# A change to a kernel

A Trainium2 kernel in raw Bass. Each change is traced through the code before it is run; then its result is given, and at the end why.

## The inputs

From the reference program:

~~~python
kernel_name = 'mk_seq_postln_d1_jaxref_r4_6d01df'
~~~

The reference program's inputs, by name, type and shape:

~~~text
L0_attn_x: float32 [16, 512, 256]
L0_attn_Wq: float32 [256, 256]
L0_attn_bq: float32 [256]
L0_attn_Wk: float32 [256, 256]
L0_attn_bk: float32 [256]
L0_attn_Wv: float32 [256, 256]
L0_attn_bv: float32 [256]
L0_attn_Wo: float32 [256, 256]
L0_attn_bo: float32 [256]
L0_ffn_wqkv: float32 [2, 256, 1536]
L0_ffn_q_scale: float32 [2, 64]
L0_ffn_k_scale: float32 [2, 64]
L0_ffn_wo: float32 [2, 512, 256]
L0_ffn_ln_g: float32 [2, 256]
L0_ffn_ln_b: float32 [2, 256]
L0_ffn_w1: float32 [2, 256, 1364]
L0_ffn_b1: float32 [2, 1364]
L0_ffn_w2: float32 [2, 682, 256]
L0_ffn_b2: float32 [2, 256]
~~~

## The kernel

This version passes the check below. Parts that the changes do not touch are left out, as marked.

~~~python
from contextlib import ExitStack
import numpy as np
import concourse.bass as bass
from concourse import mybir
F32 = mybir.dt.float32
F32R = mybir.dt.float32r
BF16 = mybir.dt.bfloat16
ACT = mybir.ActivationFunctionType
ALU = mybir.AluOpType
AX = mybir.AxisListType
P = 128
SEQS, SEQ, CH = 16, 512, 256
TILES = SEQ // P
CT = CH // P
# ... lines 15 to 19 left out
def need(engine, sem, value):
    if not (isinstance(value, int) and value <= 0):
        engine.wait_ge(sem, value)
def lagged(n, u, lag, steps):
    return (n, 0, u - lag) if u >= lag else (n - 1, 1, u - lag + steps)
def exists(n):
    return not isinstance(n, int) or 0 <= n < SEQS
def less_at_of(ready_at, u):
# ... lines 28 to 34 stand in the diff
        return ctx.enter_context(nc.semaphore("a_" + name))
    def bank(name, shape=(P, 512)):
        return ctx.enter_context(nc.psum_tensor("a_" + name, list(shape), F32))
    wq, wk, wv, wo = (sb(n, [P, CT, CH]) for n in ("wq", "wk", "wv", "wo"))
# ... lines 39 to 55 left out
    oT = [sb(f"oT{i}", [P, CT, P]) for i in range(2)]
    resid = [sb(f"r{i}", [P, CH]) for i in range(2)]
    stats, carrier, mv = sb("stats", [P, 6]), sb("carrier", [P, 1]), [sb(f"mv{i}", [P, 2]) for i in range(2)]
    vareps, rstd, shift = ([sb(f"{n}{i}", [P, 1]) for i in range(2)] for n in ("ve", "rs", "sh"))
    normed = [sb(f"n{i}", [P, CH]) for i in range(2)]
    S = bank("S", (P, HEADS, P))
# ... lines 62 to 93 left out
    s_oT = sem("oT")
# ... lines 95 to 104 left out
    READY_AT = tuple(at[1] for at in QK_AT)
# ... lines 106 to 123 left out
    def parts_at(u):
        first = [(i, part) for i in range(4) if u == READY_AT[i] + 1 for part in range(2)]
        last = [(i, 2) for i in range(4) if u == READY_AT[i] + 2]
        return first[:1] + last + first[1:]
# ... lines 128 to 135 left out
    def _(sp):
# ... lines 137 to 139 left out
        def load_rows(n, qt):
            need(sp, s_r, TILES * n + qt - 1)
# ... lines 142 to 155 left out
        sp.dma_start(bo_row[:], w["bo"].unsqueeze(0)).then_inc(s_w, 16)
# ... lines 157 to 188 left out
    def _(pool):
        def sum_heads(n, u):
            U = UNITS * n + u
            e = probs[u % NE]
            need(pool, s_zt, 2 * U)
            pool.wait_ge(s_exp, 4 * U + 4)
            nc.gpsimd.tensor_tensor(z8[:], e[:, 0:8], e[:, 8:16], ALU.add).then_inc(s_zt, 1)
            pool.wait_ge(s_zt, 2 * U + 1)
            need(pool, s_z, U - 3)
            nc.gpsimd.tensor_tensor(z4[u % 4][:], z8[:, 0:4], z8[:, 4:8], ALU.add).then_inc(s_zt, 1)
        def normalise(n, u):
            e = probs[u % NE][:, DVE_HEADS:]
            pool.wait_ge(s_zi, UNITS * n + u + 1)
            nc.gpsimd.tensor_tensor(e, e, zinv[u % 2][:].unsqueeze(1).to_broadcast([P, HEADS - DVE_HEADS, P]),
                                    ALU.mult).then_inc(s_pp, 1)
        def rstd_of(n, qt):
            m = TILES * n + qt
            pool.wait_ge(s_st, 3 * m + 3)
            need(pool, s_n, m - 1)
            nc.gpsimd.tensor_tensor(rstd[qt % 2][:], vareps[qt % 2][:], half[:, 0:1], ALU.pow).then_inc(s_rs, 1)
# ... lines 209 to 223 left out
    def _(act):
        def evacuate_xT(n):
            for ct in range(CT):
                act.wait_ge(s_pt, 8 * n + ct + 1)
                nc.scalar.activation(xT[:, ct], B[ct][:], ACT.Copy).then_inc(s_xT, 1)
# ... lines 229 to 236 left out
        def ln_of_z(n, u):
            U = UNITS * n + u
            act.wait_ge(s_z, U + 1)
            need(act, s_zp, U)
            nc.scalar.activation(ln_z[:], Z, ACT.Ln, scale=1.0 / Z_SCALE).then_inc(s_lz, 1)
            act.wait_ge(s_lz, U + 1)
            need(act, s_pp, U - 1)
            nc.scalar.activation(zinv[u % 2][:], ln_z[:], ACT.Exp, scale=-1.0).then_inc(s_zi, 1)
        def zinv_to_psum(n, u):
            U = UNITS * n + u
            need(act, s_av, U)
            nc.scalar.activation(ZI, ln_z[:], ACT.Exp, scale=-1.0).then_inc(s_zp, 1)
        nc.scalar.preload_act_table_set("natural_log_exp_and_others")
# ... lines 250 to 253 left out
        def normalise_rows(nn, qt):
            m = TILES * nn + qt
            act.wait_ge(s_sh, m + 1)
            need(act, s_out[qt % 2], 16 * (2 * nn + qt // 2))
            nc.scalar.activation(normed[qt % 2][:], resid[qt % 2][:], ACT.Identity, bias=shift[qt % 2][:, 0:1],
                                 scale=rstd[qt % 2][:, 0:1]).then_inc(s_n, 1)
        def one(n, par, r):
            for u in units_of(n):
                if exists(n):
                    U = UNITS * n + u
                    need(act, s_av, U - NE + 1)
                    for b in range(4):
                        hs = slice(4 * b, 4 * b + 4)
                        act.wait_ge(s_sub, 4 * U + b + 1)
                        nc.scalar.activation(probs[u % NE][:, hs], S[:, hs], ACT.Exp, scale=HDIM ** -0.5).then_inc(s_exp, 1)
# ... lines 269 to 277 left out
                if uu % TILES == TILES - 1 and exists(nn):
                    qt = uu // TILES
                    act.wait_ge(s_av, UNITS * nn + uu + 1)
                    need(act, s_Y, TILES * nn + qt - 1)
                    nc.scalar.activation(oT[qt % 2][:], O[:, 0:CT], ACT.Copy, scale=1.0 / Z_SCALE).then_inc(s_oT, 1)
# ... lines 283 to 292 left out
    def _(dve):
        def evacuate_v(n, par, j):
            need(dve, s_av, UNITS * (n - 1))
# ... lines 296 to 298 left out
            for e in range(2):
                last = nc.vector.tensor_tensor(
                    v_pad[par][:, 2 * j:2 * j + 2, :, 48 * e:48 * e + HDIM], src[:, :, :, e],
                    bias[:, :, e].unsqueeze(1).to_broadcast([P, 2, HEADS // 2, HDIM]), ALU.add)
# ... lines 303 to 314 left out
        def one(n, par, r):
            for u in units_of(n):
                if exists(n):
                    U = UNITS * n + u
                    dve.wait_ge(s_S, 2 * U + 1)
                    need(dve, s_nm, U)
# ... lines 321 to 332 left out
                    need(dve, s_sub, 4 * U - 4)
# ... lines 334 to 337 left out
                if residual_now:
# ... lines 339 to 341 left out
                    need(dve, s_n, TILES * nr + qt - 1)
                    nc.vector.tensor_tensor(resid[qt % 2][:], Y, x_res[qt % 2][:], ALU.add).then_inc(s_r, 1)
                if exists(nn):
                    dve.wait_ge(s_zp, UNITS * nn + uu + 1)
                    e = probs[uu % NE][:, :DVE_HEADS]
                    nc.vector.tensor_tensor(e, e, ZI.unsqueeze(1).to_broadcast([P, DVE_HEADS, P]),
                                            ALU.mult).then_inc(s_p, 1)
                nn, back, uu = lagged(n, u, 8, UNITS)
                if uu % TILES == TILES - 1 and exists(nn):
# ... lines 351 to 353 left out
                    need(dve, s_n, m - 1)
                    nc.vector.tensor_scalar(shift[qt % 2][:], mv[qt % 2][:, 0:1], rstd[qt % 2][:, 0:1], -1.0,
                                            ALU.mult, ALU.mult).then_inc(s_sh, 1)
                nn, back, uu = lagged(n, u, 7, UNITS)
                if uu % TILES == TILES - 1 and exists(nn):
# ... lines 359 to 364 left out
                    nc.vector.tensor_scalar(vareps[qt % 2][:], mv[qt % 2][:, 1:2], EPS, None, ALU.add).then_inc(s_st, 1)
# ... lines 366 to 374 left out
    def _(pe):
        def piece_free(n, piece):
            if piece < 2:
                need(pe, s_vv, 2 * n - 1 + piece)
# ... lines 379 to 382 left out
        def transpose_x(n):
            for ct in range(CT):
                piece_free(n, ct)
                for t in range(TILES):
                    last = nc.tensor.transpose(B[ct][:, t * P:(t + 1) * P], x_tok[:, t, ct * P:(ct + 1) * P], ident[:])
                last.then_inc(s_pt, 1)
        def project_qk(n, i, k):
# ... lines 390 to 394 left out
            last = nc.tensor.matmul(B[ot][:], (wq, wk)[which][:, k, ot * P:(ot + 1) * P], xT[:, k],
                                    start=(k == 0), stop=(k == CT - 1), skip_group_check=True)
            if k == CT - 1:
                last.then_inc(s_pt, 1)
        def less_part(n, i, part):
            which, ot = divmod(i, CT)
            pe.wait_ge(s_part, part_count(n, i, part))
            nc.tensor.matmul(B[ot][:], minus_identb[:], parts[which][:, part, ot], start=False, stop=True,
                             skip_group_check=True).then_inc(s_less, 1)
        def project_v(n, tile, k):
# ... lines 405 to 407 left out
            last = nc.tensor.matmul(B[j][:, t * CH:(t + 1) * CH], xT[:, k, tile * P:(tile + 1) * P], wv[:, k],
                                    start=(k == 0), stop=(k == CT - 1), skip_group_check=True)
            if t == 1 and k == CT - 1:
                last.then_inc(s_pt, 1)
        def output(n, uu):
            qt = uu // TILES
            m = TILES * n + qt
            pe.wait_ge(s_oT, m + 1)
            nc.tensor.matmul(Y, ones_b[:], bo_rows[:], start=True, stop=False, skip_group_check=True)
            for k in range(CT):
                last = nc.tensor.matmul(Y, oT[qt % 2][:, k], wo[:, k], start=False, stop=(k == CT - 1),
                                        skip_group_check=True)
            last.then_inc(s_Y, 1)
        def scores_bank(n, par, r, u, b):
# ... lines 422 to 427 left out
            need(pe, s_exp, 4 * U - 3 + b)
# ... lines 429 to 434 left out
        def less_max(U, u):
            pe.wait_ge(s_nm, U + 1)
            for b in range(4):
                nc.tensor.matmul(S[:, 4 * b:4 * b + 4], identr[:],
                                 negmax[u % 2][:].unsqueeze(1).to_broadcast([P, 4, P]),
                                 start=False, stop=True, skip_group_check=True).then_inc(s_sub, 1)
        def times_v(nn, uu, pn, part):
            qt, kt = uu // TILES, uu % TILES
            t, e = divmod(part, 2)
            if part == 0:
                if kt == 0:
                    need(pe, s_oT, TILES * nn + qt)
# ... lines 447 to 451 left out
            for g in range(4):
                last = nc.tensor.matmul(
                    O[32 * g:32 * g + 32, t], v_pad[pn][:, kt, 4 * t + g, 32 * e:32 * e + 32],
                    probs[uu % NE][:, JH * t + 2 * g + e], start=(kt == 0 and t == 0 and e == 0),
                    stop=(kt == TILES - 1 and e == 1 and t == 1), tile_position=(0, 32 * g),
                    skip_group_check=True)
            if part == 3:
                last.then_inc(s_av, 1)
        def sum_z(nn, uu, pair):
            U = UNITS * nn + uu
            if pair == 0:
                need(pe, s_lz, U)
                pe.wait_ge(s_zt, 2 * U + 2)
            for j in (2 * pair, 2 * pair + 1):
                last = nc.tensor.matmul(Z, ident[:], z4[uu % 4][:, j], start=(j == 0), stop=(j == 3),
                                        skip_group_check=True)
# ... lines 468 to 526 left out
                            if V_AT[tile] == u:
                                project_v(n + 1, tile, k)
        sequences(pe, one)
def make_constants(nc, ctx):
    def sb(name, shape, dtype=F32):
# ... lines 532 to 555 stand in the diff
INNER = LHEADS * LDIM
HID = int(CH * 4 * 2 / 3)
CHUNKS = -(-HID // P)
HC = -(-HID // CHUNKS)
LAST = HID - (CHUNKS - 1) * HC
ALL_SEQS = LAYERS * SEQS
ALL_TILES = ALL_SEQS * TILES
MASKED = -1e30
PAIRS = INNER // P
IH = INNER // P
def layer_of(n):
    return n // SEQS
def load_layer(nc, ctx, tag):
    def sb(name, shape, dtype=F32):
        return ctx.enter_context(nc.sbuf_tensor(f"w{tag}_" + name, shape, dtype))
    return {"o": sb("o", [P, IH, CH]), "w2": sb("w2", [P, CHUNKS, CH]),
# ... lines 572 to 575 left out
    name, layer = SPLITS[j]
# ... lines 577 to 589 left out
def layers(nc, ctx, x_a, x_b, y_out, w, W, raw, consts):
    ident, half, identb = consts["ident"], consts["minus_half"], consts["identb"]
    def sb(name, shape, dtype=F32):
        return ctx.enter_context(nc.sbuf_tensor("b_" + name, shape, dtype))
    def sem(name):
        return ctx.enter_context(nc.semaphore("b_" + name))
    def bank(name, shape=(P, 512)):
        return ctx.enter_context(nc.psum_tensor("b_" + name, list(shape), F32))
    x_tok = [sb(f"x{i}", [P, TILES, CH]) for i in range(2)]
    x2 = [sb(f"x2{i}", [P, TILES, CH]) for i in range(2)]
    base_tab = sb("base_tab", [P, TILES, 4, LDIM])
    tab = [sb("tab0", [P, TILES, 4, LDIM]), base_tab]
# ... lines 602 to 607 stand in the diff
    w1 = sb("w1", [P, 2, CT, 2 * HID], F32R)
# ... lines 609 to 618 stand in the diff
    v = sb("v", [P, TILES, INNER])
    mx = sb("mx", [P, 4])
    nb = [sb(f"nb{i}", [P, 4]) for i in range(2)]
    probs = [sb(f"p{i}", [P, 4, 2 * P]) for i in range(2)]
# ... lines 623 to 629 stand in the diff
    mv, ve, rstd, shift = ([sb(f"{n}{i}", [P, 2]) for i in range(2)] for n in ("mv", "ve", "rstd", "shift"))
    hn = sb("hn", [P, CH])
    hnT = sb("hnT", [P, 2, CT, SEQ], F32R)
    hnT32 = sb("hnT32", [P, CT, P])
# ... lines 634 to 642 left out
    M = bank("M")
    F = [bank(f"F{i}", (P, 2, 2 * P)) for i in range(2)]
    s_w = sem("weights")
    s_c = sem("constants")
    s_tab = sem("tables")
    s_x = [sem(f"x_loaded{i}") for i in range(2)]
# ... lines 649 to 654 stand in the diff
    s_high, s_split = sem("weights_high"), sem("weights_split")
    s_q, s_k, s_v = sem("q"), sem("k"), sem("v")
    s_sq = sem("squares")
    s_ve = sem("v_evacuated")
    s_rot = sem("rot_products")
# ... lines 660 to 665 stand in the diff
    s_qkTe = sem("qkT_evacuated")
    s_qkTl = sem("qkT_low")
    s_S = sem("scores")
    s_mx = sem("row_max")
    s_nb = sem("exp_bias")
    s_pr = sem("probs")
    s_PT = sem("probs_transposed")
# ... lines 673 to 681 stand in the diff
    s_st = sem("ln_stats")
    s_rs = sem("ln_rstd")
    s_lsh = sem("ln_shift")
    s_hn = sem("ln_normed")
# ... lines 686 to 698 left out
    def split_weights(j):
        dst, cols = (wqkv, 3 * INNER) if SPLITS[j][0] == "wqkv" else (w1, 2 * HID)
        return raw[:, :, 0:cols], dst[:, HIGH], dst[:, LOW]
    def split_at(n, w_):
        return {(0, 2): 1, (SEQS - 1, 2): 2, (SEQS, 3): 3}.get((n, w_)) if isinstance(n, int) else None
# ... lines 704 to 708 left out
    def gated(engine, unit, n, w_, t):
# ... lines 710 to 712 left out
        cols = slice(t * P, (t + 1) * P)
        engine.wait_ge(s_ge, 2 * m + h + 1)
        engine.wait_ge(s_Fa, 3 * (TILES * m + 2 * h + 2))
        unit.tensor_tensor(a_sb[h][0:HC, 0:CHUNKS - 1, cols], a_sb[h][0:HC, 0:CHUNKS - 1, cols],
                           g_sb[h][0:HC, 0:CHUNKS - 1, cols], ALU.mult)
        unit.tensor_tensor(a_sb[h][0:LAST, CHUNKS - 1, cols], a_sb[h][0:LAST, CHUNKS - 1, cols],
                           g_sb[h][0:LAST, CHUNKS - 1, cols], ALU.mult).then_inc(s_um[t], 1)
    def tile_exists(t):
        return not isinstance(t, int) or 0 <= t < ALL_TILES
    def seq_exists(n):
        return not isinstance(n, int) or 0 <= n < ALL_SEQS
    def sequences(engine, one):
# ... lines 725 to 728 left out
        for layer, first, end in ((0, 4, SEQS - 2), (1, SEQS + 2, 2 * SEQS - 2)):
            with engine.Fori(0, (end - first) // 2) as i:
                for j in range(2):
                    one(2 * i + (first + j), j, i + first // 2, lambda d: layer)
# ... lines 733 to 737 left out
    def _(sp):
# ... lines 739 to 745 left out
        H = LDIM // 2
        for layer in range(LAYERS):
# ... lines 748 to 753 left out
        def one(n, par, r, layer):
            for w_ in range(TILES):
                T = TILES * n + w_
                j = {(0, 0): 1, (0, 3): 2, (SEQS - 1, 3): 3}.get((n, w_)) if isinstance(n, int) else None
# ... lines 758 to 761 left out
                if tile_exists(T - 1):
# ... lines 763 to 780 left out
                if w_ == (2 if isinstance(n, int) and n == SEQS + 1 else 1) and seq_exists(n + 1) and seq_exists(n):
                    need(sp, s_x2, TILES * n)
                    if isinstance(n, int) and SEQS <= n + 1 <= SEQS + 2:
# ... lines 784 to 792 left out
                if isinstance(n, int) and n == ALL_SEQS + 1 and w_ == 2:
# ... lines 794 to 797 left out
    @block.gpsimd
    def _(pool):
        def rotate(t):
            pool.wait_ge(s_rot, 2 * t + 1)
# ... lines 802 to 818 stand in the diff
            nc.gpsimd.affine_select(out=mask[i][:, 1 - i], in_=mask[i][:, 1 - i], compare_op=ALU.is_ge, fill=MASKED,
                                    base=0, pattern=[[1, P]], channel_multiplier=-1).then_inc(s_c, 1)
        rotate(0)
        norms(0, 0)
# ... lines 823 to 832 stand in the diff
                    rotate(T + 1)
                if tile_exists(T + 1):
                    norms(T + 1, (w_ + 1) % 2)
                if w_ % 2 == 0:
                    h, d, m = finished_half(n, w_)
                    if seq_exists(m) and layer(-d) == LAYERS - 1:
                        j = 2 * (m - SEQS) + h
                        pool.wait_ge(s_fs, 6 * j + 6)
                        nc.gpsimd.tensor_tensor(frstd[:, :, 0], fve[:, :, 0], half[:, 0:2], ALU.pow).then_inc(s_fr, 1)
                if tile_exists(T - 1):
                    p = (w_ + 1) % 2
                    pool.wait_ge(s_st, 4 * (T - 1) + 4)
                    need(pool, s_hn, T - 2)
                    nc.gpsimd.tensor_tensor(rstd[p][:, 0:1], ve[p][:, 0:1], half[:, 0:1], ALU.pow).then_inc(s_rs, 1)
                if w_ % 2 == 0:
                    gated(pool, nc.gpsimd, n, w_, 1)
                if isinstance(n, int) and n == ALL_SEQS + 1 and w_ == 2:
                    break
# ... lines 851 to 864 stand in the diff
                need(act, s_hnl, T - 2)
                for ct in range(CT):
# ... lines 867 to 873 stand in the diff
            for dst, src in ((hn[:, 0:P], x2[par2][:, w2_, 0:P]), (hn[:, P:CH], hs[:, w2_])):
                last = nc.scalar.activation(dst, src, ACT.Identity, bias=shift[p][:, 0:1], scale=rstd[p][:, 0:1])
            last.then_inc(s_hn, 1)
        def squares(t):
            act.wait_ge(s_q, t + 1)
            need(act, s_ss, 2 * t - 1)
# ... lines 880 to 885 stand in the diff
            nc.scalar.activation(v[:, w_], X[2][:], ACT.Copy).then_inc(s_ve, 1)
        def gate(T, i, w_, layer):
            c = 3 * (w_ % 2) + i
            rows = HC if c < CHUNKS - 1 else LAST
            act.wait_ge(s_F, 3 * (T - TILES) + i + 1)
            nc.scalar.activation(g_sb[w_ // 2][0:rows, c], F[i % 2][0:rows, 1], ACT.Identity,
                                 bias=W[layer(-1)]["b1"][0:rows, 1, c:c + 1]).then_inc(s_Fg, 1)
        def split_high(j):
            need(act, s_raw, 16 * j)
            if j == 2:
                act.wait_ge(s_v, TILES * SEQS)
            if j == 3:
                act.wait_ge(s_F, 3 * TILES * SEQS)
            src, high, _ = split_weights(j)
# ... lines 900 to 908 stand in the diff
                T = TILES * n + w_
                p = w_ % 2
                live, feed = tile_exists(T), seq_exists(n - 1)
                if tile_exists(T - 2):
                    layernorm(T - 2, p, (w_ - 2) % TILES, par if w_ >= 2 else 1 - par)
                if live:
                    act.wait_ge(s_qkT, 2 * T + 1)
                    nc.scalar.activation(qT[:, HIGH], X[0][:].rearrange("p (b q) -> p b q", q=P), ACT.Copy).then_inc(s_qkTe, 1)
                    act.wait_ge(s_qkT, 2 * T + 2)
                    nc.scalar.activation(kT[:, HIGH, :, p], X[1][:].rearrange("p (b q) -> p b q", q=P), ACT.Copy
                                         ).then_inc(s_qkTe, 1)
# ... lines 920 to 929 stand in the diff
                    squares(T + 1)
                if live:
                    act.wait_ge(s_PT, 2 * T + 1)
                    evacuate_PT(w_, 0)
                if w_ % 2 == 0:
                    h, d = (1, 2) if w_ == 0 else (0, 1)
                    m = n - d
                    if seq_exists(m):
                        act.wait_ge(s_Fg, 3 * (TILES * m + 2 * h + 2))
                        nc.scalar.activation(g_sb[h][0:HC, 0:CHUNKS - 1], g_sb[h][0:HC, 0:CHUNKS - 1], ACT.Gelu)
                        nc.scalar.activation(g_sb[h][0:LAST, CHUNKS - 1], g_sb[h][0:LAST, CHUNKS - 1], ACT.Gelu
# ... lines 941 to 946 stand in the diff
                    evacuate_v(T + 1, (w_ + 1) % TILES)
                if feed:
                    gate(T, 2, w_, layer)
                if live:
# ... lines 951 to 954 left out
                if isinstance(n, int) and n == ALL_SEQS + 1 and w_ == 2:
                    break
        def keys(w_):
            return slice(0, P) if w_ == 0 else slice(0, 2 * P)
        def exps(T, w_, hf):
            act.wait_ge(s_nb, 2 * T + hf + 1)
            for e in range(2):
                for ps in range(2):
                    i, h = 2 * e + ps, 4 * hf + 2 * ps + e
                    last = nc.scalar.activation(probs[hf][:, i, keys(w_)], SB[:, i, keys(w_)], ACT.Exp,
                                                bias=nb[hf][:, i:i + 1], scale=rn[w_ % 2][:, h:h + 1],
                                                accum_out=rs[w_ % 2][:, h:h + 1])
            last.then_inc(s_pr, 1)
        def evacuate_PT(w_, hf):
            nc.scalar.activation(PT[hf][:, :, keys(w_)], SB[:, :, keys(w_)], ACT.Copy).then_inc(s_PTe, 1)
        sequences(act, one)
    @block.vector
    def _(dve):
        def rot_products(t, w_, layer):
            for i in range(2):
                dve.wait_ge(s_sq, 2 * t + i + 1)
                need(dve, s_qkT, 2 * t - 1 + i)
                src = X[i][:].rearrange("p (h d) -> p h d", d=LDIM)
                rows = tab[layer][:, w_]
                cos = rows[:, 2 * i].unsqueeze(1).to_broadcast([P, LHEADS, LDIM])
                sin = rows[:, 2 * i + 1].unsqueeze(1).to_broadcast([P, LHEADS, LDIM])
                H = LDIM // 2
                nc.vector.tensor_tensor(t1[i][:], src, cos, ALU.mult)
                nc.vector.tensor_tensor(t2[i][:, :, 0:H], src[:, :, H:LDIM], sin[:, :, 0:H], ALU.mult)
                nc.vector.tensor_tensor(t2[i][:, :, H:LDIM], src[:, :, 0:H], sin[:, :, H:LDIM], ALU.mult
                                        ).then_inc(s_rot, 1)
            nc.vector.tensor_reduce(out=ss[:].rearrange("p (a h) -> p a h", a=2), in_=sq[:], axis=AX.X, op=ALU.add
# ... lines 987 to 993 stand in the diff
                                    .to_broadcast([P, LHEADS, LDIM]), ALU.mult).then_inc(s_kr, 1)
        def low_qkT(T, i, p):
            dst, high = ((qT[:, LOW], qT[:, HIGH]), (kT[:, LOW, :, p], kT[:, HIGH, :, p]))[i]
            dve.wait_ge(s_qkTe, 2 * T + i + 1)
            nc.vector.tensor_tensor(dst, X[i][:].rearrange("p (b q) -> p b q", q=P), high, ALU.subtract
                                    ).then_inc(s_qkTl, 1)
        def row_max(T, w_, hf):
            cols = slice(0, P) if w_ == 0 else slice(0, 2 * P)
            dve.wait_ge(s_S, 2 * T + hf + 1)
            nc.vector.tensor_reduce(out=mx[:], in_=SB[:, :, cols], axis=AX.X, op=ALU.max).then_inc(s_mx, 1)
            dve.wait_ge(s_mx, 2 * T + hf + 1)
            nc.vector.scalar_tensor_tensor(
                out=nb[hf][:].rearrange("p (e s) -> p e s", e=2), in0=mx[:].rearrange("p (e s) -> p e s", e=2),
                scalar=-1.0, in1=rn[w_ % 2][:, 4 * hf:4 * hf + 4].rearrange("p (s e) -> p e s", e=2),
                op0=ALU.mult, op1=ALU.mult).then_inc(s_nb, 1)
        def value(T, i, w_, layer):
            c = 3 * (w_ % 2) + i
            rows = HC if c < CHUNKS - 1 else LAST
            dve.wait_ge(s_Fg, 3 * (T - TILES) + i + 1)
            nc.vector.tensor_scalar(a_sb[w_ // 2][0:rows, c], F[i % 2][0:rows, 0],
                                    W[layer(-1)]["b1"][0:rows, 0, c:c + 1], None, ALU.add).then_inc(s_Fa, 1)
# ... lines 1015 to 1018 left out
        def low_hT(T, w_):
            p = (w_ + 1) % 2
            dve.wait_ge(s_hTe, T + 2)
            nc.vector.tensor_tensor(hT0[p][:, LOW], X[2][:, 0:P], hT0[p][:, HIGH], ALU.subtract)
            nc.vector.tensor_tensor(hT1[p][:, LOW, 1:P + 1], X[2][:, P:2 * P], hT1[p][:, HIGH, 1:P + 1], ALU.subtract)
# ... lines 1024 to 1030 stand in the diff
        for layer in range(LAYERS):
            need(dve, s_tab, TILES * layer)
            for t in range(TILES):
                nc.vector.tensor_tensor(tab[layer][:, t], base_tab[:, t], srow[layer][:], ALU.mult).then_inc(s_tab, 1)
        dve.wait_ge(s_tab, LAYERS * TILES)
        rot_products(0, 0, 0)
        scale_k(0, 0)
        def one(n, par, r, layer):
            for w_ in range(TILES):
                T = TILES * n + w_
                p = w_ % 2
                live, feed = tile_exists(T), seq_exists(n - 1)
                if tile_exists(T - 2):
                    dve.wait_ge(s_rs, T - 1)
# ... lines 1045 to 1066 stand in the diff
                    n1, w1_ = back(n, w_, 1)
                    p1 = par if w_ >= 1 else 1 - par
                    dve.wait_ge(s_wo, T)
                    nc.vector.tensor_tensor(x2[p1][:, w1_], M[:, 0:CH], x_tok[p1][:, w1_], ALU.add).then_inc(s_x2, 1)
                if finished(n, w_, layer):
                    final_stats(*finished(n, w_, layer))
                if tile_exists(T + 1):
# ... lines 1074 to 1082 left out
                if tile_exists(T + 1):
# ... lines 1084 to 1086 left out
                if tile_exists(T - 1):
# ... lines 1088 to 1098 left out
                    nc.vector.tensor_scalar(ve[q][:, 0:1], mv[q][:, 1:2], EPS, None, ALU.add).then_inc(s_st, 1)
                h, d, m = output_half(n, w_)
                if seq_exists(m):
                    t, pm = w_ % 2, par if d == 2 else 1 - par
                    dve.wait_ge(s_w2, 4 * m + 2 * h + t + 1)
                    if t == 0 and not (isinstance(m, int) and m == 0):
                        dve.wait_ge(s_stored[h], 16 * m)
                    nc.vector.tensor_tensor(xo[h][:, t], F[1][:, t], x2[pm][:, 2 * h + t], ALU.add).then_inc(s_xo, 1)
                if split_at(n, w_) is not None:
                    split_low(split_at(n, w_))
                if isinstance(n, int) and n == ALL_SEQS + 1 and w_ == 2:
# ... lines 1110 to 1113 left out
        def final_stats(m, h):
# ... lines 1115 to 1117 left out
            nc.vector.tensor_tensor(xo[h][:], xo[h][:], x0[h][:], ALU.add).then_inc(s_fs, 1)
# ... lines 1119 to 1126 left out
            nc.vector.tensor_scalar(fve[:, :, 0], fmv[:, :, 1], EPS, None, ALU.add).then_inc(s_fs, 1)
        def final_norm(m, h):
            j = 2 * (m - SEQS) + h
            dve.wait_ge(s_fr, j + 1)
            for t in range(2):
                last = nc.vector.tensor_scalar(y[h][:, t], xo[h][:, t], fmv[:, t, 0:1], frstd[:, t, 0:1],
                                               ALU.subtract, ALU.mult)
            last.then_inc(s_y, 1)
        sequences(dve, one)
    @block.tensor
    def _(pe):
        PART_PAIRS = [(HIGH, HIGH), (HIGH, LOW), (LOW, HIGH)]
        def keys(w_):
# ... lines 1140 to 1147 stand in the diff
                if wn == 0:
                    pe.wait_ge(s_x[pn], x_count(n + 1, pn))
                for ct in range(CT):
                    last = nc.tensor.transpose(X[2][:, ct * P:(ct + 1) * P], x_tok[pn][:, wn, ct * P:(ct + 1) * P], ident[:])
            if tile_exists(T - 2):
                pe.wait_ge(s_hn, T - 1)
                for ct in range(CT):
                    last = nc.tensor.transpose(X[2][:, (2 + ct) * P:(3 + ct) * P], hn[:, ct * P:(ct + 1) * P], ident[:])
            last.then_inc(s_hT, 1)
        counts = {}
        def x_count(n, pn):
            return 16 * (n // 2 + 1) if isinstance(n, int) else counts["next"]
        def projection_ready(t, layer):
            pe.wait_ge(s_hTl, t + 1)
            if isinstance(t, int) and t % (TILES * SEQS) == 0:
                pe.wait_ge(s_split, SPLITS.index(("wqkv", layer)) + 1)
            need(pe, s_qkTl, 2 * t)
        def project(i, signal):
            for k in range(CT):
                for a, b in PART_PAIRS:
                    last = nc.tensor.matmul(X[i][:], hT_of(k, a), wqkv[:, b, k, i * INNER:(i + 1) * INNER],
# ... lines 1169 to 1172 left out
        def hT_of(k, part):
            p = tile_parity["next"]
            return hT0[p][:, part] if k == 0 else hT1[p][:, part, 0:P]
        def scores(T, w_, hf):
            need(pe, s_PTe, 2 * T + hf)
            cols = keys(w_)
            m = mask[w_ % 2][:].rearrange("p a q -> p (a q)")[:, cols]
            for e in range(2):
                nc.tensor.matmul(SB[:, 2 * e:2 * e + 2, cols], identb[:],
                                 m.unsqueeze(1).to_broadcast([P, 2, cols.stop]), start=True, stop=False,
                                 skip_group_check=True)
            if hf == 0:
                pe.wait_ge(s_qkTl, 2 * T + 2)
            for ps in range(2):
                for e in range(2):
                    rows = slice(64 * e, 64 * e + 64)
                    for a, b in PART_PAIRS:
                        last = nc.tensor.matmul(SB[:, 2 * e + ps, cols], qT[rows, a, 2 * hf + ps],
                                                kT[rows, b, 2 * hf + ps].rearrange("p a q -> p (a q)")[:, cols],
                                                start=False, stop=True, skip_group_check=True)
            last.then_inc(s_S, 1)
        def transpose_probs(T, w_, hf):
            pe.wait_ge(s_pr, 2 * T + hf + 1)
            for i in range(4):
                for a in range(1 if w_ == 0 else 2):
                    last = nc.tensor.transpose(SB[:, i, a * P:(a + 1) * P], probs[hf][:, i, a * P:(a + 1) * P], ident[:])
            last.then_inc(s_PT, 1)
# ... lines 1200 to 1213 stand in the diff
            f = 3 * (T - TILES) + i
            c, hf = 3 * (w_ % 2) + i, w_ // 2
            if i == 0:
                if w_ % 2 == 0:
                    pe.wait_ge(s_hnl, T - 2)
                if isinstance(T, int) and T % (TILES * SEQS) == TILES:
                    pe.wait_ge(s_split, SPLITS.index(("w1", layer(-1))) + 1)
                need(pe, s_Fa, f)
            elif i == 1:
                need(pe, s_Fa, f - 2)
                need(pe, s_xo, T - 6)
# ... lines 1225 to 1227 left out
            for part in range(2):
                for k in range(CT):
                    col = part * HID + c * HC
                    for a, b in PART_PAIRS:
                        last = nc.tensor.matmul(F[i % 2][0:size, part], w1[:, a, k, col:col + size],
                                                hnT[:, b, k, hf * 2 * P:(hf + 1) * 2 * P],
                                                start=(k == 0 and (a, b) == PART_PAIRS[0]),
# ... lines 1235 to 1241 stand in the diff
        project(0, s_q)
        project(1, s_k)
        project(2, s_v)
        def one(n, par, r, layer):
            for w_ in range(TILES):
                T = TILES * n + w_
                live, feed = tile_exists(T), seq_exists(n - 1)
                counts["next"] = 16 * (r + 1 + par)
                tile_parity["next"] = (w_ + 1) % 2
                if live:
                    pe.wait_ge(s_qr, T + 1)
                    for b in range(PAIRS):
                        last = nc.tensor.transpose(X[0][:, b * P:(b + 1) * P], t1[0][:, 2 * b:2 * b + 2].rearrange("p h d -> p (h d)"), ident[:])
                    last.then_inc(s_qkT, 1)
                    pe.wait_ge(s_kr, T + 1)
                    for b in range(PAIRS):
                        last = nc.tensor.transpose(X[1][:, b * P:(b + 1) * P], t1[1][:, 2 * b:2 * b + 2].rearrange("p h d -> p (h d)"), ident[:])
# ... lines 1259 to 1261 left out
                if tile_exists(T + 1) or tile_exists(T - 2):
                    transpose_h(T, n, w_, par)
                if tile_exists(T - 1):
                    n1, w1_ = back(n, w_, 1)
                    times_v(T - 1, w1_, 1)
# ... lines 1267 to 1281 stand in the diff
                    last.then_inc(s_wo, 1)
                if tile_exists(T + 1):
                    project(1, s_k)
                if live:
# ... lines 1286 to 1288 left out
                if live:
                    scores(T, w_, 1)
                    need(pe, s_x2, T)
                    pe.wait_ge(s_ve, T + 1)
                    times_v(T, w_, 0)
                if tile_exists(T + 1):
# ... lines 1295 to 1298 left out
                if seq_exists(m):
# ... lines 1300 to 1305 left out
                    for c in range(CHUNKS):
                        rows = HC if c < CHUNKS - 1 else LAST + 1
                        last = nc.tensor.matmul(F[1][:, t], a_sb[h][0:rows, c, t * P:(t + 1) * P],
                                                W[layer(-d)]["w2"][0:rows, c], start=(c == 0), stop=(c == CHUNKS - 1))
# ... lines 1310 to 1312 left out
                if isinstance(n, int) and n == ALL_SEQS + 1 and w_ == 2:
                    break
        sequences(pe, one)
def rotary_tables():
    d = np.arange(0, LDIM, 2, dtype=np.float32)
    t = np.arange(SEQ, dtype=np.float32)
    freqs = t[:, None] * (np.float32(1.0) / np.float32(10000.0) ** (d / np.float32(LDIM)))[None, :]
    base = (d + np.float32(0.4 * LDIM)) / np.float32(1.4 * LDIM)
    scale = base[None, :] ** ((t - np.float32(SEQ // 2)) / np.float32(64.0))[:, None]
    cos, sin = np.cos(freqs), np.sin(freqs)
    both = lambda a, b: np.concatenate([a, b], axis=1)
    q = [np.float32(8.0) * both(cos * scale, cos * scale), np.float32(8.0) * both(-sin * scale, sin * scale)]
    k = [both(cos / scale, cos / scale), both(-sin / scale, sin / scale)]
    return np.stack(q + k, axis=1).astype(np.float32)
def build(nc, w, y_out):
    x_a = nc.dram_tensor("x_after_heads", (SEQS, SEQ, CH), F32).ap()
    x_b = nc.dram_tensor("x_after_layer", (SEQS, SEQ, CH), F32).ap()
    with ExitStack() as ctx:
        consts = make_constants(nc, ctx)
        W0 = load_layer(nc, ctx, 0)
        raw = ctx.enter_context(nc.sbuf_tensor("raw_weights", [P, CT, 3 * INNER], F32))
        with ExitStack() as stage:
            head_attention(nc, stage, w["x"], w, x_a, consts, W0, raw)
        with ExitStack() as stage:
            W1 = load_layer(nc, stage, 1)
            layers(nc, stage, x_a, x_b, y_out, w, [W0, W1], raw, consts)
def kernel(**inputs):
# ... lines 1340 to 1347 left out
    def swapped(a):
        return np.concatenate([a[..., LDIM // 2:], a[..., :LDIM // 2]], axis=-1)
# ... lines 1350 to 1369 left out
~~~

## The check

Each version is built for the chip and then run in the instruction-level simulator with its race detector on. The run must end, and the outputs must be finite and agree with the reference within bounds. A version can fail by a data race, a semaphore race, a deadlock, NaN or inf, wrong values, a read of memory that it has not written, or a refusal by the build. The simulator fills memory that was never written with NaN and refuses most reads of bytes that still belong to an earlier tile.

## Change 1, to the kernel above

~~~diff
--- before.py
+++ after.py
@@ -28,7 +28,7 @@
     return [(i, 1) for i in range(4) if u == ready_at[i] + 2] + [(i, 0) for i in range(4) if u == ready_at[i] + 1]
 def head_attention(nc, ctx, x_in, w, x_out, consts, W0=None, raw=None):
     ident, identr, half = consts["ident"], consts["identr"], consts["minus_half"]
-    ones_row, minus_identb = consts["ones_row"], consts["minus_identb"]
+    minus_identb = consts["minus_identb"]
     def sb(name, shape, dtype=F32):
         return ctx.enter_context(nc.sbuf_tensor("a_" + name, shape, dtype))
     def sem(name):
@@ -532,24 +532,23 @@
         return ctx.enter_context(nc.sbuf_tensor("c_" + name, shape, dtype))
     c = {"ident": sb("ident", [P, P]), "identr": sb("identr", [P, P], F32R),
          "identb": sb("identb", [P, P], BF16), "minus_identb": sb("minus_identb", [P, P], BF16),
-         "minus_half": sb("half", [P, 16]), "ones_row": sb("ones", [1, P])}
+         "minus_half": sb("half", [P, 16])}
     s_i = ctx.enter_context(nc.semaphore("c_identity"))
     with nc.Block() as block:
         @block.gpsimd
         def _(pool):
             nc.gpsimd.memset(c["minus_half"][:], -0.5).then_inc(s_i, 1)
-            nc.gpsimd.memset(c["ones_row"][:], 1.0).then_inc(s_i, 1)
             nc.gpsimd.memset(c["ident"][:], 0.0).then_inc(s_i, 1)
-            pool.wait_ge(s_i, 3)
+            pool.wait_ge(s_i, 2)
             nc.gpsimd.affine_select(out=c["ident"][:], in_=c["ident"][:], compare_op=ALU.not_equal, fill=1.0, base=0,
                                     pattern=[[-1, P]], channel_multiplier=1).then_inc(s_i, 1)
         @block.vector
         def _(dve):
-            dve.wait_ge(s_i, 4)
+            dve.wait_ge(s_i, 3)
             nc.vector.tensor_copy(c["identr"][:], c["ident"][:]).then_inc(s_i, 1)
             nc.vector.tensor_copy(c["identb"][:], c["ident"][:]).then_inc(s_i, 1)
             nc.vector.tensor_scalar(c["minus_identb"][:], c["ident"][:], -1.0, None, ALU.mult).then_inc(s_i, 1)
-            dve.wait_ge(s_i, 7)
+            dve.wait_ge(s_i, 6)
     return c
 LAYERS = 2
 LHEADS, LDIM = 8, 64
@@ -602,6 +601,7 @@
     srow = [sb(f"srow{i}", [P, 4, LDIM]) for i in range(LAYERS)]
     mask = [sb(f"mask{i}", [P, 2, P], BF16) for i in range(2)]
     zero_col = sb("zero_col", [P, 1])
+    one_col = sb("one_col", [P, 1])
     carrier = sb("carrier", [P, 1])
     HIGH, LOW = 0, 1
     wqkv = sb("wqkv", [P, 2, CT, 3 * INNER], F32R)
@@ -609,10 +609,13 @@
     hT0 = [sb(f"hT0{i}", [P, 2, P], F32R) for i in range(2)]
     hT1 = [sb(f"hT1{i}", [P, 2, P + 2], F32R) for i in range(2)]
     sq = sb("sq", [P, 2, LHEADS, LDIM])
+    rwide = sq[:, 1].rearrange("p h d -> p (h d)")
     t1 = [sb(f"t1{i}", [P, LHEADS, LDIM]) for i in range(2)]
     t2 = [sb(f"t2{i}", [P, LHEADS, LDIM]) for i in range(2)]
     ss = sb("ss", [P, 2 * LHEADS])
     ssc = sb("ssc", [P, 2 * LHEADS])
+    ln_ss, guess = sb("ln_ss", [P, 2 * LHEADS]), sb("guess", [P, 2 * LHEADS])
+    newton, three_halves = sb("newton", [P, 2 * LHEADS]), sb("three_halves", [P, 2 * LHEADS])
     rn = [sb(f"rn{i}", [P, 2 * LHEADS]) for i in range(2)]
     qT = sb("qT", [P, 2, PAIRS, P], F32R)
     kT = sb("kT", [P, 2, PAIRS, 2, P], F32R)
@@ -623,7 +626,7 @@
     rs = [sb(f"rs{i}", [P, LHEADS]) for i in range(2)]
     rinv = sb("rinv", [P, LHEADS])
     PT = [sb(f"PT{i}", [P, 4, 2 * P]) for i in range(2)]
-    o_n = sb("o_n", [P, INNER])
+    oU = sb("oU", [P, IH, P])
     oT = sb("oT", [P, IH, P])
     hs = sb("hs", [P, TILES, P])
     stats = sb("stats", [P, 2, 6])
@@ -649,6 +652,7 @@
     s_x0 = [sem(f"x0_loaded{i}") for i in range(2)]
     s_hT = sem("hT")
     s_hTe = sem("hT_evacuated")
+    s_hne = sem("hnT_evacuated")
     s_hTl = sem("hT_low")
     s_hnl = sem("hnT_low")
     s_raw = sem("raw_weights")
@@ -660,6 +664,9 @@
     s_ss = sem("sums_of_squares")
     s_qr = sem("q_rotated")
     s_ks = sem("k_sum")
+    s_ls = sem("ln_squares")
+    s_gs = sem("norms_guessed")
+    s_nw = sem("newton_step")
     s_rn = sem("norms")
     s_kr = sem("k_rotated")
     s_qkT = sem("qkT")
@@ -673,9 +680,10 @@
     s_PTe = sem("PT_evacuated")
     s_AV = sem("av")
     s_ri = sem("row_sums_inverted")
-    s_on = sem("o_normalised")
-    s_oT = sem("oT")
-    s_oTe = sem("oT_evacuated")
+    s_rw = sem("inverses_widened")
+    s_oU = sem("oU_evacuated")
+    s_R = sem("inverse_sums_spread")
+    s_oTn = sem("oT_normalised")
     s_wo = sem("o_projected")
     s_x2 = sem("x2")
     s_sh = [sem(f"shifted{i}") for i in range(TILES)]
@@ -802,17 +810,30 @@
             nc.gpsimd.tensor_tensor(t1[0][:], t1[0][:], t2[0][:], ALU.add).then_inc(s_qr, 1)
             pool.wait_ge(s_rot, 2 * t + 2)
             nc.gpsimd.tensor_tensor(t1[1][:], t1[1][:], t2[1][:], ALU.add).then_inc(s_ks, 1)
+        def spread_inverses(t):
+            pool.wait_ge(s_ri, t + 1)
+            need(pool, s_R, t)
+            nc.gpsimd.tensor_tensor(sq[:, 1], rinv[:].unsqueeze(2).to_broadcast([P, LHEADS, LDIM]),
+                                    one_col[:].unsqueeze(2).to_broadcast([P, LHEADS, LDIM]), ALU.mult).then_inc(s_rw, 1)
         def norms(t, p):
-            pool.wait_ge(s_ss, 2 * t + 2)
+            pool.wait_ge(s_gs, t + 1)
+            nc.gpsimd.tensor_tensor(newton[:], guess[:], guess[:], ALU.mult).then_inc(s_nw, 1)
+            pool.wait_ge(s_nw, 3 * t + 1)
+            nc.gpsimd.tensor_tensor(newton[:], newton[:], ssc[:], ALU.mult).then_inc(s_nw, 1)
+            pool.wait_ge(s_nw, 3 * t + 2)
+            nc.gpsimd.tensor_tensor(newton[:], newton[:], three_halves[:], ALU.add).then_inc(s_nw, 1)
+            pool.wait_ge(s_nw, 3 * t + 3)
             need(pool, s_pr, 2 * t - 2)
-            nc.gpsimd.tensor_tensor(rn[p][:], ssc[:], half[:], ALU.pow).then_inc(s_rn, 1)
+            nc.gpsimd.tensor_tensor(rn[p][:], newton[:], guess[:], ALU.mult).then_inc(s_rn, 1)
         nc.gpsimd.memset(zero_col[:], 0.0).then_inc(s_c, 1)
+        nc.gpsimd.memset(three_halves[:], 1.5).then_inc(s_c, 1)
+        nc.gpsimd.memset(one_col[:], 1.0).then_inc(s_c, 1)
         for i in range(2):
             nc.gpsimd.memset(hT1[i][:].bitcast(F32), 0.0).then_inc(s_c, 1)
             nc.gpsimd.memset(a_sb[i][:], 1.0).then_inc(s_c, 1)
             nc.gpsimd.memset(mask[i][:], 0.0).then_inc(s_c, 1)
         nc.gpsimd.memset(hs[:], 0.0).then_inc(s_c, 1)
-        pool.wait_ge(s_c, 8)
+        pool.wait_ge(s_c, 10)
         for i in range(2):
             nc.gpsimd.affine_select(out=mask[i][:, i], in_=mask[i][:, i], compare_op=ALU.is_ge, fill=MASKED, base=0,
                                     pattern=[[-1, P]], channel_multiplier=1).then_inc(s_c, 1)
@@ -823,10 +844,12 @@
         def one(n, par, r, layer):
             for w_ in range(TILES):
                 T = TILES * n + w_
+                if tile_exists(T - 1):
+                    spread_inverses(T - 1)
                 if tile_exists(T - 2):
                     slot = (w_ - 2) % TILES
                     cols = slice(slot * P, (slot + 1) * P)
-                    pool.wait_ge(s_hTe, T + 2)
+                    pool.wait_ge(s_hne, T - 1)
                     nc.gpsimd.tensor_tensor(hnT[:, LOW, :, cols], hnT32[:], hnT[:, HIGH, :, cols], ALU.subtract
                                             ).then_inc(s_hnl, 1)
                 if tile_exists(T + 1):
@@ -851,14 +874,16 @@
         sequences(pool, one)
     @block.scalar
     def _(act):
-        def evacuate_hT(T, n, w_, layer):
+        def evacuate_hT(T, w_):
             act.wait_ge(s_hT, T + 2)
             if tile_exists(T + 1):
                 p = (w_ + 1) % 2
                 nc.scalar.activation(hT0[p][:, HIGH], X[2][:, 0:P], ACT.Copy)
                 nc.scalar.activation(hT1[p][:, HIGH, 1:P + 1], X[2][:, P:2 * P], ACT.Copy)
                 last_col = zero_col[:] if (w_ + 1) % TILES == TILES - 1 else X[2][:, 2 * P - 1:2 * P]
-                last = nc.scalar.activation(hT1[1 - p][:, HIGH, 0:1], last_col, ACT.Copy)
+                nc.scalar.activation(hT1[1 - p][:, HIGH, 0:1], last_col, ACT.Copy).then_inc(s_hTe, 1)
+        def evacuate_hnT(T, n, w_, layer):
+            act.wait_ge(s_hT, T + 2)
             if tile_exists(T - 2):
                 n2, w2_ = back(n, w_, 2)
                 W2 = W[layer(0 if w_ >= 2 else -1)]
@@ -867,7 +892,7 @@
                     for dst in (hnT[:, HIGH, ct, w2_ * P:(w2_ + 1) * P], hnT32[:, ct]):
                         last = nc.scalar.activation(dst, X[2][:, (2 + ct) * P:(3 + ct) * P], ACT.Identity,
                                                     bias=W2["ln_b"][:, ct:ct + 1], scale=W2["ln_g"][:, ct:ct + 1])
-            last.then_inc(s_hTe, 1)
+                last.then_inc(s_hne, 1)
         def layernorm(t, p, w2_, par2):
             act.wait_ge(s_lsh, t + 1)
             need(act, s_hT, t + 3)
@@ -880,6 +905,12 @@
             nc.scalar.activation(sq[:, 0], X[0][:], ACT.Square).then_inc(s_sq, 1)
             act.wait_ge(s_k, t + 1)
             nc.scalar.activation(sq[:, 1], X[1][:], ACT.Square).then_inc(s_sq, 1)
+        def guess_norms(t):
+            act.wait_ge(s_ss, 2 * t + 2)
+            nc.scalar.activation(ln_ss[:], ssc[:], ACT.Ln, scale=-2.0).then_inc(s_ls, 1)
+            act.wait_ge(s_ls, t + 1)
+            need(act, s_rn, t)
+            nc.scalar.activation(guess[:], ln_ss[:], ACT.Exp, scale=-0.5).then_inc(s_gs, 1)
         def evacuate_v(t, w_):
             act.wait_ge(s_v, t + 1)
             need(act, s_AV, t - 2)
@@ -900,9 +931,11 @@
             nc.scalar.activation(high, src, ACT.Copy).then_inc(s_high, 1)
         split_high(0)
         act.wait_ge(s_w, WEIGHTS)
-        act.wait_ge(s_c, 12)
-        evacuate_hT(-1, -1, 3, lambda d: 0)
+        act.wait_ge(s_c, 14)
+        evacuate_hT(-1, 3)
         squares(0)
+        nc.scalar.preload_act_table_set("natural_log_exp_and_others")
+        guess_norms(0)
         evacuate_v(0, 0)
         def one(n, par, r, layer):
             for w_ in range(TILES):
@@ -920,10 +953,12 @@
                 if feed:
                     gate(T, 0, w_, layer)
                 if tile_exists(T + 1) or tile_exists(T - 2):
-                    evacuate_hT(T, n, w_, layer)
+                    evacuate_hT(T, w_)
                 if tile_exists(T - 1):
-                    act.wait_ge(s_oT, T)
-                    nc.scalar.activation(oT[:], M[:], ACT.Copy).then_inc(s_oTe, 1)
+                    act.wait_ge(s_AV, T)
+                    nc.scalar.activation(oU[:], M[:].rearrange("p (b q) -> p b q", q=P), ACT.Copy).then_inc(s_oU, 1)
+                if tile_exists(T - 2):
+                    evacuate_hnT(T, n, w_, layer)
                 if live:
                     exps(T, w_, 0)
                 if tile_exists(T + 1):
@@ -941,6 +976,10 @@
                                              ).then_inc(s_ge, 1)
                 if feed:
                     gate(T, 1, w_, layer)
+                if w_ % 2 == 0:
+                    nc.scalar.preload_act_table_set("natural_log_exp_and_others")
+                if tile_exists(T + 1):
+                    guess_norms(T + 1)
                 if live:
                     exps(T, w_, 1)
                 if tile_exists(T + 1):
@@ -987,7 +1026,7 @@
                                     ).then_inc(s_ss, 1)
             dve.wait_ge(s_ss, 2 * t + 1)
             need(dve, s_rn, t)
-            nc.vector.tensor_scalar(ssc[:], ss[:], 1e-24, None, ALU.max).then_inc(s_ss, 1)
+            nc.vector.tensor_scalar(ssc[:], ss[:], 1e-24, -0.5, ALU.max, ALU.mult).then_inc(s_ss, 1)
         def scale_k(t, p):
             dve.wait_ge(s_rn, t + 1)
             nc.vector.tensor_tensor(t1[1][:], t1[1][:], rn[p][:, LHEADS:2 * LHEADS].unsqueeze(2)
@@ -1024,7 +1063,7 @@
             last_col = zero_col[:] if (w_ + 1) % TILES == TILES - 1 else X[2][:, 2 * P - 1:2 * P]
             nc.vector.tensor_tensor(hT1[1 - p][:, LOW, 0:1], last_col, hT1[1 - p][:, HIGH, 0:1], ALU.subtract
                                     ).then_inc(s_hTl, 1)
-        dve.wait_ge(s_c, 12)
+        dve.wait_ge(s_c, 14)
         split_low(0)
         low_hT(-1, 3)
         dve.wait_ge(s_w, WEIGHTS)
@@ -1045,22 +1084,22 @@
                     need(dve, s_hn, T - 3)
                     nc.vector.tensor_scalar(shift[p][:, 0:1], mv[p][:, 0:1], rstd[p][:, 0:1], -1.0,
                                             ALU.mult, ALU.mult).then_inc(s_lsh, 1)
+                if tile_exists(T - 1):
+                    dve.wait_ge(s_pr, 2 * T)
+                    need(dve, s_rw, T - 1)
+                    nc.vector.reciprocal(rinv[:], rs[1 - p][:]).then_inc(s_ri, 1)
                 if live:
                     low_qkT(T, 0, p)
                 if live:
                     low_qkT(T, 1, p)
                 if feed:
                     value(T, 0, w_, layer)
-                if tile_exists(T - 1):
-                    dve.wait_ge(s_AV, T)
-                    nc.vector.reciprocal(rinv[:], rs[1 - p][:]).then_inc(s_ri, 1)
-                    dve.wait_ge(s_ri, T)
-                    nc.vector.tensor_tensor(o_n[:].rearrange("p (h d) -> p h d", d=LDIM),
-                                            M[:].rearrange("p (h d) -> p h d", d=LDIM),
-                                            rinv[:].unsqueeze(2).to_broadcast([P, LHEADS, LDIM]), ALU.mult
-                                            ).then_inc(s_on, 1)
                 if tile_exists(T + 1):
                     low_hT(T, w_)
+                if tile_exists(T - 1):
+                    dve.wait_ge(s_R, T)
+                    nc.vector.tensor_tensor(oT[:], M[:].rearrange("p (b q) -> p b q", q=P), oU[:], ALU.mult
+                                            ).then_inc(s_oTn, 1)
                 if live:
                     row_max(T, w_, 0)
                 if tile_exists(T - 1):
@@ -1140,8 +1179,9 @@
             return slice(0, P) if w_ == 0 else slice(0, 2 * P)
         def transpose_h(T, n, w_, par):
             need(pe, s_ve, min(T + 1, ALL_TILES) if isinstance(T, int) else T + 1)
-            if not (isinstance(T, int) and T < 0):
-                pe.wait_ge(s_hTe, T + 1)
+            if tile_exists(T - 1):
+                need(pe, s_hTe, T + 1 if not isinstance(T, int) else min(T + 1, ALL_TILES))
+            need(pe, s_hne, T - 2)
             if tile_exists(T + 1):
                 wn = (w_ + 1) % TILES
                 pn = par if w_ < TILES - 1 else 1 - par
@@ -1200,14 +1240,16 @@
         def times_v(t, w_, hf):
             pe.wait_ge(s_PTe, 2 * t + hf + 1)
             slots = 1 if w_ == 0 else 2
-            for e in range(2):
-                for ps in range(2):
-                    i, h = 2 * e + ps, 4 * hf + 2 * ps + e
-                    for a in range(slots):
-                        first = hf == 0 and i == 0 and a == 0
-                        last = nc.tensor.matmul(M[:, h * LDIM:(h + 1) * LDIM], PT[hf][:, i, a * P:(a + 1) * P],
-                                                v[:, w_ if a == w_ % 2 else w_ - 1, h * LDIM:(h + 1) * LDIM], start=first,
-                                                stop=(hf == 1 and i == 3 and a == slots - 1), skip_group_check=True)
+            for ps in range(2):
+                b = 2 * hf + ps
+                for a in range(slots):
+                    for e in range(2):
+                        rows, h = slice(64 * e, 64 * e + 64), 2 * b + e
+                        last = nc.tensor.matmul(M[rows, b * P:(b + 1) * P],
+                                                v[:, w_ if a == w_ % 2 else w_ - 1, h * LDIM:(h + 1) * LDIM],
+                                                PT[hf][:, 2 * e + ps, a * P:(a + 1) * P],
+                                                start=(b == 0 and a == 0), stop=(b == IH - 1 and a == slots - 1),
+                                                tile_position=(0, 64 * e), skip_group_check=True)
             if hf == 1:
                 last.then_inc(s_AV, 1)
         def hidden(T, i, w_, layer):
@@ -1235,7 +1277,7 @@
                                                 stop=(k == CT - 1 and (a, b) == PART_PAIRS[-1]))
             last.then_inc(s_F, 1)
         pe.wait_ge(s_w, WEIGHTS)
-        pe.wait_ge(s_c, 12)
+        pe.wait_ge(s_c, 14)
         tile_parity["next"] = 0
         transpose_h(-1, -1, 3, 1)
         projection_ready(0, 0)
@@ -1267,15 +1309,16 @@
                 if live:
                     scores(T, w_, 0)
                 if tile_exists(T - 1):
-                    pe.wait_ge(s_on, T)
+                    pe.wait_ge(s_rw, T)
+                    pe.wait_ge(s_oU, T)
                     for b in range(IH):
-                        last = nc.tensor.transpose(M[:, b * P:(b + 1) * P], o_n[:, b * P:(b + 1) * P], ident[:])
-                    last.then_inc(s_oT, 1)
+                        last = nc.tensor.transpose(M[:, b * P:(b + 1) * P], rwide[:, b * P:(b + 1) * P], ident[:])
+                    last.then_inc(s_R, 1)
                 if tile_exists(T + 1):
                     projection_ready(T + 1, layer(0 if w_ < 3 else 1))
                     project(0, s_q)
                 if tile_exists(T - 1):
-                    pe.wait_ge(s_oTe, T)
+                    pe.wait_ge(s_oTn, T)
                     wo = W[layer(0 if w_ >= 1 else -1)]["o"]
                     for b in range(IH):
                         last = nc.tensor.matmul(M[:, 0:CH], oT[:, b], wo[:, b], start=(b == 0), stop=(b == IH - 1))
~~~

### Trace

1. Hunks in order.
- `head_attention`, `make_constants`: `ones_row` and its memset go; waits on `s_i` 3/4/7 become 2/3/6.
- New SBUF: `one_col`, `ln_ss`, `guess`, `newton`, `three_halves`; `oU` replaces `o_n`; `rwide` aliases `sq[:, 1]`.
- New semaphores: `s_hne`, `s_ls`, `s_gs`, `s_nw`, `s_rw`, `s_oU`, `s_R`, `s_oTn`; `s_on`, `s_oT`, `s_oTe` go.
- Pool: `spread_inverses` writes `sq[:, 1]`; `norms` becomes a Newton step; two more memsets, `s_c` 8 becomes 10; the `hnT` LOW step waits on `s_hne`.
- ScalarE: `evacuate_hT` is split; `guess_norms` added; `s_c` 14; `M` copied to `oU`; table preloads.
- VectorE: `ssc` is scaled by -0.5; `reciprocal` moves earlier; `oT = M * oU`.
- TensorE: waits in `transpose_h`; `times_v` writes `M` transposed; `rwide` is transposed into `M`.

2. Constant counts. `s_i`: two memsets give 2, `affine_select` 3, three VectorE instructions 6. `s_c`: 3 + 2×3 + 1 = 10 memsets, four `affine_select` give 14. All match. The printed `output` uses `ones_b`; other possible uses of `ones_row` lie in lines left out.

3. Newton arithmetic. `ssc = -0.5·s` with `s = max(ss, 1e-24)`. `Ln` at scale -2 gives ln s, and `guess = s^-0.5`. Then `(guess²·ssc + 1.5)·guess` is one Newton step for the inverse root. Its guards:
- The Pool chain waits `s_nw` 3t+1, 3t+2, 3t+3: 1, 2, 3 at t=0, then 4, 5, 6.
- `guess` is overwritten after `need(act, s_rn, t)`; `ssc` after `need(dve, s_rn, t)`, which follows both of its readers.
- `ln_ss(t)` waits `s_ss` 2t+2, behind `s_rn` t, behind `s_gs` t.
- `newton(t)` waits `s_gs` t+1, behind `s_rn` t.

Every buffer here has its writer before its first read.

4. `sq[:, 1]` now has two writers and two readers. Iteration T should run: Pool write (T-1), TensorE transposes, ScalarE `Square` (T+1), VectorE `tensor_reduce` (T+1).
- Pool write before the transposes: `pe.wait_ge(s_rw, T)`.
- Transposes before `Square`: `act.wait_ge(s_k, t + 1)`; `project(1, s_k)` follows the transposes on TensorE. The Trainium skill, "PSUM — Partial Sum Buffer", states that matmuls start and complete in program order.
- Previous transposes before the Pool write: `need(pool, s_R, t)`.
- Is the reduce of `rot_products(T)` finished before `spread_inverses(T - 1)`? At T=1 the Pool ran `norms(1)` in iteration 0. It waited `s_gs` 2; `guess_norms(1)` waited `s_ss` 4, whose increment waited `s_ss` 3, the reduce. At T=50 the chain is `s_gs` 51, `s_ss` 102, 101. At T=128 the last `norms(127)` ran in iteration 126, earlier still.

The dropped direct wait on `s_ss` is thus replaced by the chain through `s_gs`.

5. `rinv` and `rs`. `reciprocal` waits `s_pr` 2T, both `exps` of tile T-1 (T=1: 2), and `s_rw` T-1 for the Pool's previous read. `rs[1-p]` is next written by `exps(T+1, 0)`, which waits `s_nb` from `row_max(T+1, 0)`. That follows VectorE's `wait_ge(s_R, T)`, behind `s_rw` T and `s_ri` T, so the read is complete.

6. Bank `M` in iteration T.
- `times_v(T-1, 1)` raises `s_AV` to T; ScalarE waits for it and raises `s_oU` to T; the transposes wait `s_oU` T.
- VectorE waits `s_R` T, so its read of `oU` is ordered through TensorE.
- `wo` matmuls wait `s_oTn` T; `x2` waits `s_wo` T; `times_v(T, 0)` has `need(pe, s_x2, T)`.
- `oU` is rewritten after `s_AV` T+1 and `oT` after `s_R` T+1, both later on TensorE than their readers' waits.

The `oT` product has one PSUM input. No two engines meet in `M`.

7. New `times_v`. The output is `[64, 128]` at partition 64e with `tile_position=(0, 64 * e)`; `v` is `[128, 64]`, `PT` is `[128, 128]`. Head 2b+e = 4hf+2ps+e agrees with index 2e+ps in `exps`. `start` falls on b=0, a=0 for both e, each clearing its own two quadrants. Later b find clear bits and overwrite; a=1 adds. The `rwide` transpose gives partition 64e+d, column q the value `rinv[q, 2b+e]`, matching `oU`. Values hold.

8. Bank `X[2]`. The old kernel raised `s_hTe` after all reads of the bank in `evacuate_hT`, including columns 2P to 4P, and `low_hT` waits `dve.wait_ge(s_hTe, T + 2)` before VectorE reads `X[2][:, 0:P]`, `X[2][:, P:2 * P]` and `last_col`. Now `s_hTe` fires at the end of `evacuate_hT`, and `evacuate_hnT` reads `X[2][:, (2 + ct) * P:(3 + ct) * P]` afterwards. Does anything keep that read apart from `low_hT`? First trip with both, T=2:
- ScalarE raises `s_hTe` to 4, waits `s_AV` 2, copies `oU`, then in `evacuate_hnT` waits `s_hT` 4 (met) and `need(act, s_hnl, 0)` (no wait). Four activations read `X[2]`.
- VectorE before `low_hT(2)` waits `s_rs`, `s_pr` 4, `s_rw` 1, `s_qkTe` 5 and 6, and `s_hTe` 4 (`value` is skipped at n=0). None follows `s_hne` 1; VectorE never waits on `s_hne`.
- `s_AV` 2 comes from `times_v(1, 1)`, whose waits `s_ve`, `s_hTe` 3 and `s_PTe` do not depend on `low_hT(2)`. The `s_hTl` 4 wait stands in `projection_ready(3)`, later on TensorE.

`X[2]` is filled across columns 0 to 4P, 512 fp32 on 128 partitions: one bank, all quadrants. The Trainium skill, "PSUM — Partial Sum Buffer", states that a ScalarE read and a VectorE read of one bank and quadrant collide even on disjoint columns, with wrong data for the readers. The two streams are unordered, and stay so up to T=126.

9. `s_hTe` and `s_hne` counts. `s_hTe` gains one for T=-1 to 126, 128 in all; `transpose_h` caps its wait at 128 and the last wait of `low_hT` is 128. `s_hne` reaches T-1 in iteration T; the Pool waits T-1, TensorE T-2. At T=0 the `s_hTe` wait is skipped, but `need(pe, s_ve, 1)` follows `project(2, s_v)`, behind `s_hTl` 1. `project(2, s_v)` also writes `X[2]`; its call near line 1295 is left out. In printed lines, the old cover through `s_hTl` and `s_hTe` no longer includes the `hnT` reads, though `times_v(T, 0)` waits `s_PTe` 2T+1, issued later on ScalarE.

10. Cycles. `spread_inverses(T - 1)` needs `s_ri` T, from the head of VectorE's iteration T, which needs `s_rs` T-1 from the Pool's iteration T-1. `guess_norms(T + 1)` needs `rot_products(T + 1)`, after `squares(T + 1)`; its call site is left out. The printed waits form no cycle.

11. Weighing. Counts, arithmetic and the reuse of `sq[:, 1]` close. The open fault is step 8: unordered ScalarE and VectorE reads of bank `X[2]`, present on every trip from T=2, though overlap in time depends on the schedule. The forecast is a failure by PSUM bank conflict, met first at T=2.

Verdict before the run: it fails with a data race (chance of passing: 30 in 100).

### Result

The version failed with a data race.

~~~text
PsumBankConflict: PSUM bank conflict (core 0): Activation READ(b_X2) and the earlier DVE READ(b_X2) both use PSUM bank 2, partitions 0-31, and nothing orders them: the earlier instruction is DVE instruction #1551 and engine Activation is only synchronized with DVE instructions through #1546.
Prior Instruction I-17989 : DVE TensorTensor out=[dt.float32r@b_hT11_set+131:[[260, 128], [1, 128]]] in=[dt.float32@b_X2_set+128:[[512, 128], [1, 128]], dt.float32r@b_hT11_set+1:[[260, 128], [1, 128]]] op=AluOpType.subtract 
Current Instruction I-14456 : ACT Activation wait:S[b_hT]>=4 out=[dt.float32r@b_hnT_set:[[2048, 128], [1, 128]]] in=[dt.float32@b_X2_set+256:[[512, 128], [1, 128]], dt.float32@w0_b_set:[[2, 128], [1, 1]], dt.float32@w0_g_set:[[2, 128], [1, 1]], 0] func=ActivationFunctionType.Identity 
~~~

## Trying a fix

Step 8 found this fault. The message pairs Activation I-14456, which reads `b_X2` from column 256 into `hnT` behind `b_hT` 4, with DVE #1551 (I-17989), a subtraction in `low_hT(2)`; Activation is synchronized only through DVE #1546. `evacuate_hnT` has to wait for `s_hTl`, capped because `low_hT` stops after T=126.

~~~diff
--- before.py
+++ after.py
@@ -884,4 +884,5 @@
                 nc.scalar.activation(hT1[1 - p][:, HIGH, 0:1], last_col, ACT.Copy).then_inc(s_hTe, 1)
         def evacuate_hnT(T, n, w_, layer):
+            act.wait_ge(s_hTl, min(T + 2, ALL_TILES) if isinstance(T, int) else T + 2)
             act.wait_ge(s_hT, T + 2)
             if tile_exists(T - 2):
~~~

`low_hT(T)` raises `s_hTl` to T+2 and the next one waits for a later `s_hTe`, so both readers of `X[2]` alternate. The cap of 128 equals the last count. On VectorE nothing printed before `low_hT(T)` needs `s_hne` T-1 or a later ScalarE step, so no cycle shows. The risk is a second fault hidden behind this one, in left-out lines or in the split `s_hTe` cover; it weighs less than the closed ordering. Chance of passing: 77 in 100.

The patched version passed the check.

The run confirms that the added wait satisfies the check; on a chip it was not run. The patch cures the fault: it orders the four `hnT` reads after `low_hT`. "`evacuate_hnT` has to wait" is too strong: `low_hT` could instead wait for `s_hne` T-1 from T=2, since nothing printed before those reads needs `low_hT(T)`. The run showed no second fault.

## Why change 1 failed

The deciding rule is in the Trainium skill, "PSUM — Partial Sum Buffer": two engines must not access one bank and quadrant at once, read against read included. Before the change, `last.then_inc(s_hTe, 1)` followed every read of the bank in `evacuate_hT`, so the wait in `low_hT` covered them all.

On a chip, that page reports, overlapping reads raise `PSUM_COLLISION` and mostly return wrong data.

The trace in hindsight. Step 8 decided it, naming the pair, the bank and the trip T=2.

Two steps hold false words. Step 8: "`times_v(1, 1)`, whose waits `s_ve`, `s_hTe` 3 and `s_PTe`"; `times_v(1, 1)` waits only for `s_PTe` 4, and the `s_ve` 3 and `s_hTe` 3 waits belong to `transpose_h(2)`. Step 11: "every trip from T=2"; `low_hT` stops at T=126, as step 8 has it.

Step 11's doubt about overlap in time is settled for the checker: a missing order suffices. Steps 2, 9 and 10 rested in part on left-out lines. The patch does not touch step 9's doubt on `project(2, s_v)`, and the patched version raised no report there.

To carry over. When a PSUM evacuation is split and its semaphore increment moves to an earlier instruction, list every engine that waited on that semaphore before touching the same bank, and check that the remaining reads are still ordered against it. Reads of disjoint columns of one bank and quadrant by ScalarE and VectorE need that order too.
